# Expert phase: starting values for four handshake semaphores (gather/scatter gating, transpose, evacuation, output accumulate) and the wait targets shifted to match

A Trainium2 kernel in raw Bass, reviewed for correctness before it was run.

## The reference

~~~python
import numpy as np
import jax
import jax.numpy as jnp
def _softmax(x, axis=-1):
    return jax.nn.softmax(x, axis=axis)
def _gelu(x):
    return jax.nn.gelu(x, approximate=True)
def _silu(x):
    return jax.nn.silu(x)
def _sigmoid(x):
    return jax.nn.sigmoid(x)
def _layernorm(x, axis=-1, eps=1e-05):
    m = jnp.mean(x, axis=axis, keepdims=True)
    v = jnp.var(x, axis=axis, keepdims=True)
    return (x - m) / jnp.sqrt(v + eps)
def _scatter_add(tgt, idx, src, axis=0):
    return tgt.at[idx].add(src)
def _segment_sum(src, seg, n):
    return jax.ops.segment_sum(src, seg, n)
kernel_name = 'mk_flamingo_gated_d1_seqx_r4_bc7f53'
def setup_inputs(seed: int=0):
    np.random.seed(seed)
    _w = jnp.asarray
    def _rec_inputs():
        import jax
        import jax.numpy as jnp
        _rk = jax.random.key(seed)
        x = 7.22e-05 + 1 * jax.random.normal(jax.random.fold_in(_rk, 1), (64, 128, 256), jnp.float32)
        _lenS = 128 - jax.random.randint(jax.random.fold_in(_rk, 7), (64,), 0, max(1, 128 // 4) + 1, jnp.int32)
        _lenS2 = 128 - jax.random.randint(jax.random.fold_in(_rk, 8), (64,), 0, max(1, 128 // 4) + 1, jnp.int32)
        _ctx_1024P = jax.random.normal(jax.random.fold_in(_rk, 11), (64, 16, 256), jnp.float32)
        _ctx_1024c = jax.random.dirichlet(jax.random.fold_in(_rk, 511), 0.3 * jnp.ones((16,), jnp.float32), (64, 128))
        _ctx_1024t = jnp.einsum('bsk,bkd->bsd', _ctx_1024c, _ctx_1024P)
        _ctx_1024t = _ctx_1024t * jax.lax.rsqrt(jnp.mean(jnp.square(_ctx_1024t)) + 1e-12) * 0.953939
        ctx_1024 = 4.13588e-05 + 0.999923 * (_ctx_1024t + 0.3 * jax.random.normal(jax.random.fold_in(_rk, 611), (64, 128, 256), jnp.float32))
        _g = jax.random.normal(jax.random.fold_in(_rk, 9001), (2, 1), jnp.float32)
        _g = jnp.sign(_g) * jnp.maximum(jnp.abs(_g), 1.0) + (_g == 0) * 1.0
        g_xattn = _g[0]
        g_ffn = _g[1]
        return (x, ctx_1024, g_xattn, g_ffn)
    x, ctx_1024, g_xattn, g_ffn = _rec_inputs()
    def _L0_xattn_setup():
        import jax, jax.numpy as jnp
        import numpy as np
        B, S, D, H, W = (2, 1024, 256, 16, 16)
        HD = D // H
        key = jax.random.key(seed)
        ks = jax.random.split(key, 10)
        std = 0.02
        mk_w = lambda k: jax.random.normal(k, (D, D), jnp.float32) * std
        mk_b = lambda k: jax.random.normal(k, (D,), jnp.float32) * std
        return {'query': jax.random.normal(ks[0], (B, S, D), jnp.float32), 'kv': jax.random.normal(ks[1], (B, S, D), jnp.float32), 'Wq': mk_w(ks[2]), 'bq': mk_b(ks[3]), 'Wk': mk_w(ks[4]), 'bk': mk_b(ks[5]), 'Wv': mk_w(ks[6]), 'bv': mk_b(ks[7]), 'Wo': mk_w(ks[8]), 'bo': mk_b(ks[9]), 'is_causal': 1}
    _L0_xattn_all = _L0_xattn_setup()
    _L0_xattn_in = {k: v for k, v in _L0_xattn_all.items() if k in ('Wq', 'bq', 'Wk', 'bk', 'Wv', 'bv', 'Wo', 'bo')}
    del _L0_xattn_all
    def _L0_ffn_setup():
        import jax, jax.numpy as jnp
        import numpy as np
        TOP_K = 2
        CAP_FACTOR = 1.25
        MIN_CAPACITY = 4
        key = jax.random.key(seed)
        k1, k2, k3, k4 = jax.random.split(key, 4)
        B, T, C, E = (8, 512, 256, 8)
        x = jax.random.normal(k1, (B, T, C), dtype=jnp.float32)
        w_g = jax.random.normal(k2, (E, C), dtype=jnp.float32) * 0.02
        c_fc = jax.random.normal(k3, (E, C, 4 * C), dtype=jnp.float32) * 0.02
        c_proj = jax.random.normal(k4, (E, 4 * C, C), dtype=jnp.float32) * 0.02
        return {'x': x, 'w_g': w_g, 'c_fc': c_fc, 'c_proj': c_proj}
    _L0_ffn_all = _L0_ffn_setup()
    _L0_ffn_in = {k: v for k, v in _L0_ffn_all.items() if k in ('w_g', 'c_fc', 'c_proj')}
    del _L0_ffn_all
    return {'x': x, 'ctx_1024': ctx_1024, 'g_xattn': g_xattn, 'g_ffn': g_ffn, 'L0_xattn_Wq': _L0_xattn_in['Wq'], 'L0_xattn_bq': _L0_xattn_in['bq'], 'L0_xattn_Wk': _L0_xattn_in['Wk'], 'L0_xattn_bk': _L0_xattn_in['bk'], 'L0_xattn_Wv': _L0_xattn_in['Wv'], 'L0_xattn_bv': _L0_xattn_in['bv'], 'L0_xattn_Wo': _L0_xattn_in['Wo'], 'L0_xattn_bo': _L0_xattn_in['bo'], 'L0_ffn_w_g': _L0_ffn_in['w_g'], 'L0_ffn_c_fc': _L0_ffn_in['c_fc'], 'L0_ffn_c_proj': _L0_ffn_in['c_proj']}
def reference(x, ctx_1024, g_xattn, g_ffn, L0_xattn_Wq, L0_xattn_bq, L0_xattn_Wk, L0_xattn_bk, L0_xattn_Wv, L0_xattn_bv, L0_xattn_Wo, L0_xattn_bo, L0_ffn_w_g, L0_ffn_c_fc, L0_ffn_c_proj):
    import jax
    import jax.numpy as jnp
    def _L0_xattn_ref(query, kv, Wq, bq, Wk, bk, Wv, bv, Wo, bo, is_causal):
        import jax, jax.numpy as jnp
        import numpy as np
        B, S, D, H, W = (2, 1024, 256, 16, 16)
        HD = D // H
        b, s, d = query.shape
        def split_heads(x):
            return x.reshape(b, s, H, HD).transpose(0, 2, 1, 3)
        Q = split_heads(query @ Wq.T + bq)
        K = split_heads(kv @ Wk.T + bk)
        V = split_heads(kv @ Wv.T + bv)
        pad = W - 1
        Kp = jnp.pad(K, ((0, 0), (0, 0), (pad, 0), (0, 0)))
        Vp = jnp.pad(V, ((0, 0), (0, 0), (pad, 0), (0, 0)))
        idx = jnp.arange(s)[:, None] + jnp.arange(W)[None, :]
        Kw = Kp[:, :, idx]
        Vw = Vp[:, :, idx]
        scores = jnp.einsum('bhsd,bhswd->bhsw', Q, Kw) / np.sqrt(HD).astype(np.float32)
        if is_causal:
            mask = jnp.arange(W)[None, :] <= jnp.arange(s)[:, None]
            scores = jnp.where(mask[None, None], scores, -jnp.inf)
        attn = jax.nn.softmax(scores, axis=-1)
        out = jnp.einsum('bhsw,bhswd->bhsd', attn, Vw)
        out = out.transpose(0, 2, 1, 3).reshape(b, s, d)
        return out @ Wo.T + bo
    def _L0_ffn_ref(x, w_g, c_fc, c_proj):
        import jax, jax.numpy as jnp
        import numpy as np
        TOP_K = 2
        CAP_FACTOR = 1.25
        MIN_CAPACITY = 4
        B, T, C = x.shape
        E = w_g.shape[0]
        N = B * T
        capacity = max(MIN_CAPACITY, int(CAP_FACTOR * N * TOP_K / E))
        xf = x.reshape(N, C)
        logits = xf @ w_g.T
        top_logits, top_idx = jax.lax.top_k(logits, TOP_K)
        router_probs = jax.nn.softmax(top_logits, axis=-1)
        oh = jax.nn.one_hot(top_idx, E, dtype=jnp.int32)
        oh_t = oh.transpose(1, 0, 2).reshape(TOP_K * N, E)
        pos = jnp.cumsum(oh_t, axis=0).reshape(TOP_K, N, E).transpose(1, 0, 2)
        rank = jnp.sum((pos - 1) * oh, axis=-1)
        valid = rank < capacity
        probs_masked = router_probs * valid.astype(router_probs.dtype)
        rank_c = jnp.clip(rank, 0, capacity - 1)
        contrib = xf[:, None, :] * valid[..., None].astype(xf.dtype)
        buf = jnp.zeros((E, capacity, C), dtype=xf.dtype).at[top_idx, rank_c].add(contrib)
        h = jnp.einsum('ecd,edf->ecf', buf, c_fc)
        h = jnp.square(jax.nn.relu(h))
        expert_out = jnp.einsum('ecf,efd->ecd', h, c_proj)
        gathered = expert_out[top_idx, rank_c]
        out = jnp.sum(gathered * probs_masked[..., None], axis=1)
        return out.reshape(B, T, C)
    x = x + jnp.tanh(g_xattn[0]) * _L0_xattn_ref(_layernorm(x, axis=-1), ctx_1024, L0_xattn_Wq, L0_xattn_bq, L0_xattn_Wk, L0_xattn_bk, L0_xattn_Wv, L0_xattn_bv, L0_xattn_Wo, L0_xattn_bo, 1)
    x = x + jnp.tanh(g_ffn[0]) * _L0_ffn_ref(_layernorm(x, axis=-1), L0_ffn_w_g, L0_ffn_c_fc, L0_ffn_c_proj)
    return x
_drawn_inputs = setup_inputs
def setup_inputs(seed=0):
    import zlib
    import numpy as np
    out = dict(_drawn_inputs(seed))
    spreads = {}
    factors = {'L0_xattn_Wq': 8.0,
     'L0_xattn_bq': 63.064,
     'L0_xattn_Wk': 8.0,
     'L0_xattn_bk': 64.0,
     'L0_xattn_bv': 8.0,
     'L0_xattn_bo': 3.432}
    for name, (base, spread) in spreads.items():
        noise = np.random.default_rng([zlib.crc32(name.encode()), seed]).standard_normal(out[name].shape)
        drawn = base * np.exp(spread * noise) if base else spread * noise
        out[name] = jnp.asarray(drawn.astype(out[name].dtype))
    for name, factor in factors.items():
        out[name] = (out[name] * factor).astype(out[name].dtype)
    return out
~~~

## The kernel before

This version passed the check below.

Parts that the change does not touch are left out, as marked.

~~~python
from contextlib import ExitStack
import concourse.bass as bass
from concourse import mybir
F32 = mybir.dt.float32
F32R = mybir.dt.float32r
F16 = mybir.dt.float16
BF16 = mybir.dt.bfloat16
I32 = mybir.dt.int32
ALU = mybir.AluOpType
ACT = mybir.ActivationFunctionType
AX = mybir.AxisListType.X
P = 128
B, S, D = 64, 128, 256
N = B * S
H, HD, W = 16, 16, 16
DC = D // P
GB = 4
GT = GB * S
NGROUP = B // GB
V4 = 4
QB = 32
KW = QB + W
SLOT = 64
KPAD = 16
KS = KPAD + S
EPS = 1e-5
E, TOPK, F = 8, 2, 1024
CAP = max(4, int(1.25 * N * TOPK / E))
NSLOT = E * CAP
ST = NSLOT // P
STE = CAP // P
MT = 512
MTE = CAP // MT
SUB = MT // P
FC = F // P
TRASH = P
SPARE = 2 * SUB
NEG = -1.0e30
C_ID, C_BAND, C_VM, C_TRI, C_ONE = 0, 128, 128 + 512, 128 + 512 + 4, 128 + 512 + 4 + 128
C_I128 = C_ONE + 128
C_I160 = C_I128 + 128
C_TOK = C_I160 + ST
C_E8 = C_TOK + TOPK * B
C_PB = C_E8 + E
C_END = C_PB + 1
# ... lines 46 to 49 left out
def build_kernel(nc, x, ctxT, gx, gf, wqT, bq, wkT, bk, wvT, bv, woP, bo, wgT, w1, w2, consts, out):
    ctx = ExitStack()
    with ctx:
        def sb(name, shape, dt=F32):
            return ctx.enter_context(nc.sbuf_tensor(name, shape, dt))
        def sem(name):
            return ctx.enter_context(nc.semaphore(name))
        xn_rows = nc.dram_tensor("xn_rows", [N + TRASH, D], F32, kind="Internal").ap()
        cst = sb("cst", [P, C_END])
        ident = cst[:, C_ID:C_ID + P]
        vmask = cst[:, C_VM:C_VM + V4]
        tok_id = cst[:, C_TOK:C_TOK + TOPK * B]
# ... lines 62 to 68 left out
        def sa(name, shape, dt=F32):
            return att.enter_context(nc.sbuf_tensor(name, shape, dt))
        def pa(name, shape, dt=F32):
            return att.enter_context(nc.psum_tensor(name, shape, dt))
# ... lines 73 to 140 left out
        def isint(k):
            return isinstance(k, int)
        def valid(k, r, lag):
            return not isint(k) or (8 * k + r - lag >= 0 and 8 * k + r - lag < B)
        LAGS = 3
        def schedule(eng, step):
# ... lines 147 to 153 left out
        def has_next(k, r):
            return not isint(k) or 8 * k + r < B - 4
        block = att.enter_context(nc.Block())
        @block.sync
        def _(sp):
# ... lines 159 to 183 left out
            def step(k, r):
                g = (r // 4) % 2
                if r % 4 == 0 and (not isint(k) or 8 * k + r < B - 8):
                    nxt = (2 * k + r // 4 + 2) % NGROUP
                    sp.wait_ge(xn_done, gcnt(k, r))
# ... lines 189 to 193 left out
                if valid(k, r, 2):
# ... lines 195 to 199 left out
                    sp.dma_start(xn_rows[bass.ds(row, S), :], xn2[:, b]).then_inc(xn2_out[b], 16)
                if r % 4 == 3 and has_next(k, r):
                    shift_v(k, r + 4)
            schedule(sp, step)
# ... lines 204 to 211 left out
        def _(pool):
# ... lines 213 to 224 left out
            def add_xb(k, r):
                g = (r // 4) % 2
                pool.wait_ge(x_in[g], 16 * (k + r // 8 + 1))
                pool.tensor_tensor(xb[:, g], xg[:, g], gbo[:, :].unsqueeze(1).to_broadcast([P, GB, D]), ALU.add).then_inc(xb_done, 1)
            def rstd_in(k, r):
                pool.wait_ge(dve_ln, gcnt(k, r, 2))
                pool.tensor_tensor(var_e[:, :], mv[:, :, 1], eps_t[:, :], ALU.add).then_inc(var_done, 1)
                pool.wait_ge(var_done, gcnt(k, r))
                pool.tensor_tensor(rstd[:, :], var_e[:, :], mhalf[:, 0:GB], ALU.pow).then_inc(rstd_done, 1)
# ... lines 234 to 237 left out
            def step(k, r):
                if has_next(k, r):
                    if r % 4 == 0:
                        split_c(k, r + 4)
                    if r % 4 == 2:
                        if not isint(k) or r >= 4:
                            pool.wait_ge(x1_done, cnt(k, r - 3))
                        add_xb(k, r + 4)
                if valid(k, r, 2):
                    pool.wait_ge(st2_done, cnt(k, r - 2, 2))
                    pool.tensor_tensor(var_e2[:, :], mv2[:, 1:2], eps_t[:, 0:1], ALU.add).then_inc(var2_done, 1)
                    pool.wait_ge(var2_done, cnt(k, r - 2))
                    pool.tensor_tensor(rstd2[:, :], var_e2[:, :], mhalf[:, 0:1], ALU.pow).then_inc(rstd2_done, 1)
                if r % 4 == 3 and has_next(k, r) and (not isint(k) or 8 * k + r < B - 8):
                    rstd_in(k, r + 5)
            schedule(pool, step)
        @block.scalar
        def _(act):
            act.wait_ge(bias_in, 16 * 6)
            act.activation(gtanh[:, :], gates[:, :], ACT.Tanh).then_inc(init_act, 1)
            act.wait_ge(weights_in, 16 * 5)
            act.activation(w_hl[:, :, 0], w_raw[:, :], ACT.Copy).then_inc(init_act, 1)
            act.activation(bv_hl[:, 0], bv_raw[:, :], ACT.Copy).then_inc(init_act, 1)
            def prep(k, r, part):
                g = (r // 4) % 2
                if part == 0:
                    act.wait_ge(c_in[g], 16 * (k + r // 8 + 1))
                    if not isint(k) or r >= 4:
                        act.wait_ge(v_ps, gcnt(k, r - 4))
                    act.activation(c_hl[:, 0], cg[:, g], ACT.Copy).then_inc(c_hi, 1)
                    act.wait_ge(xT_ps, gcnt(k, r))
                    act.activation(xT_hl[:, 0], ps_g[:, :, :], ACT.Copy).then_inc(xT_hi, 1)
                if part == 1:
                    act.wait_ge(q_ps, gcnt(k, r))
                    if not isint(k) or r >= 4:
                        act.wait_ge(qd_done, gcnt(k, r - 4))
                    for c in range(DC):
# ... lines 275 to 284 left out
                if part == 3:
                    act.wait_ge(v_ps, gcnt(k, r))
                    act.activation(vw[:, g, 1, 0], ps_g[:, :, :].rearrange("p a (b d) -> p (a b) d", d=D), ACT.Copy).then_inc(v_hi, 1)
            def k_first(k, r):
                return isint(k) and k == 0 and r < 8
            for part in range(4):
                prep(0, 0, part)
            def step(k, r):
# ... lines 293 to 296 left out
                if valid(k, r, 1):
                    act.wait_ge(pT_ps, cnt(k, r - 1))
                    act.activation(pT[:, 0], ps_p[:, :, :].rearrange("p a (b n) -> p (a b) n", n=P), ACT.Copy).then_inc(pT_hi, 1)
                if valid(k, r, 2):
                    act.wait_ge(oT_ps, cnt(k, r - 2))
                    act.activation(oT[:, :, :, :], ps_o[0:64, :].rearrange("p (q v s) -> p v q s", q=4, v=V4), ACT.Copy).then_inc(oT_done, 1)
                if valid(k, r, 3):
                    act.wait_ge(x2T_ps, cnt(k, r - 3))
                    act.activation(x2T[:, :, :], ps_m[:, D:2 * D].rearrange("p (c n) -> p c n", c=DC), ACT.Copy).then_inc(x2T_done, 1)
                if has_next(k, r):
                    prep(k, r + 4, r % 4)
            schedule(act, step)
        @block.tensor
        def _(pe):
            def prep(k, r, part):
                g = (r // 4) % 2
                if part == 0:
                    pe.wait_ge(xn_done, gcnt(k, r))
                    if not isint(k) or r >= 4:
                        pe.wait_ge(v_hi, gcnt(k, r - 4))
                        pe.wait_ge(v_lo, gcnt(k, r - 4))
                    for c in range(DC):
                        for b in range(GB):
                            i = pe.transpose(ps_g[:, c, b * P:(b + 1) * P], xn[:, b, c * P:(c + 1) * P], ident)
                    i.then_inc(xT_ps, 1)
                if part in (1, 2):
# ... lines 323 to 358 left out
            def scores(k, r):
                g, b = (r // 4) % 2, r % 4
                if b == 0:
                    pe.wait_ge(qd_done, gcnt(k, r))
                    pe.wait_ge(k_hi, gcnt(k, r))
                    pe.wait_ge(k_lo, gcnt(k, r))
                if not isint(k) or r >= 1:
                    pe.wait_ge(s_sub, cnt(k, r - 1))
                if not isint(k) or r >= 2:
                    pe.wait_ge(rinv_done, cnt(k, r - 2))
                if not isint(k) or r >= 4:
                    pe.wait_ge(lg_done, cnt(k, r - 4))
                for half in range(2):
# ... lines 372 to 375 left out
                    for par in range(2):
                        for c in range(DC):
                            for j in range(2):
                                qb = 2 * j + par
                                for a, w in ((0, 0), (0, 1), (1, 0)):
                                    blk = b * 4 + qb
                                    i = pe.matmul(bank[:, par * 4 + c * 2 + j, 0:KW], qd[rows, g, a, c, blk].rearrange("p v s -> p (v s)"),
                                                  kT[rows, g, w, c, b, qb * QB:qb * QB + KW],
                                                  start=False, stop=(par == 1 and c == 1 and j == 1 and a == 1))
                i.then_inc(s_ps, 1)
            def turn_p(k, r):
                pe.wait_ge(e_done, cnt(k, r))
                if not isint(k) or r >= 1:
                    pe.wait_ge(o_done, cnt(k, r - 1))
                for n in range(8):
                    i = pe.transpose(ps_p[:, n // 4, (n % 4) * P:(n % 4 + 1) * P],
                                     es[:, r % 2, 2 * n:2 * n + 2].rearrange("p a s -> p (a s)"), ident)
                i.then_inc(pT_ps, 1)
            def turn_o(k, r):
                o = osb[:, :, :].rearrange("p (j a h c) d -> p j a (h c d)", j=2, h=2, a=2)
                for qb in range(4):
                    i = pe.transpose(ps_o[0:64, qb * P:(qb + 1) * P], o[:, qb // 2, qb % 2], ident)
                i.then_inc(oT_ps, 1)
            def heads_out(k, r):
# ... lines 400 to 403 left out
                pe.wait_ge(pT_lo, cnt(k, r))
                if not isint(k) or k * 8 + r < B - 1:
                    pe.wait_ge(s_sub, cnt(k, r + 1))
                else:
                    pe.wait_ge(rinv_done, cnt(k, r - 1))
                for j in range(2):
                    rows = slice(64 * j, 64 * j + 64)
                    for n in range(8):
# ... lines 412 to 414 left out
                        for a, w in ((0, 0), (0, 1), (1, 0)):
                            pe.matmul(ps_p[:, j, m * 64:(m + 1) * 64], pT[rows, a, n], vw[rows, g, par, w, b, d0:d0 + 64],
                                      start=(a == 0 and w == 0), stop=(a == 1))
                        for a in range(2):
                            i = pe.matmul(ps_s[:, j, m * SLOT + KW:m * SLOT + KW + 1], pT[rows, a, n], one_h[rows, :],
                                          start=(a == 0), stop=(a == 1))
                i.then_inc(o_ps, 1)
            def project_o(k, r):
                pe.wait_ge(oT_done, cnt(k, r))
                if not isint(k) or r >= 1:
                    pe.wait_ge(x2T_done, cnt(k, r - 1))
                for v in range(V4):
                    i = pe.matmul(ps_m[:, 0:D], oT[:, v].rearrange("p q s -> p (q s)"), wo_sb[:, v], start=(v == 0), stop=(v == V4 - 1))
                i.then_inc(y_ps, 1)
            def turn_x2(k, r):
                for c in range(DC):
                    i = pe.transpose(ps_m[:, D + c * P:D + (c + 1) * P], xn2[:, r % 2, c * P:(c + 1) * P], ident)
                i.then_inc(x2T_ps, 1)
            def route(k, r):
                pe.wait_ge(x2T_done, cnt(k, r))
                if not isint(k) or r >= 1:
                    pe.wait_ge(lg_done, cnt(k, r - 1))
                for c in range(DC):
# ... lines 438 to 463 left out
        def _(dve):
# ... lines 465 to 469 left out
            dve.wait_ge(const_in, 16)
            dve.tensor_copy(identb[:, :], ident)
            dve.tensor_copy(bandb[:, :], cst[:, C_BAND:C_BAND + 512]).then_inc(init_dve, 1)
            dve.wait_ge(init_act, 3)
# ... lines 474 to 485 left out
            def norm_out(k, r):
                g = (r // 4) % 2
                dve.wait_ge(rstd_done, gcnt(k, r))
                if not isint(k) or r >= 4:
                    dve.wait_ge(xT_ps, gcnt(k, r - 4))
                for b in range(GB):
                    i = dve.tensor_scalar(xn[:, b], xg[:, g, b], mv[:, b, 0:1], rstd[:, b:b + 1], ALU.subtract, ALU.mult)
                i.then_inc(xn_done, 1)
            def prep(k, r, part):
# ... lines 495 to 499 left out
                if part == 1:
                    dve.wait_ge(q_hi, gcnt(k, r))
                    for c in range(DC):
                        i = dve.scalar_tensor_tensor(out=q_hl[:, 1, c], in0=ps_g[:, c], scalar=bqk[:, 0, c:c + 1], in1=q_hl[:, 0, c],
                                                     op0=ALU.add, op1=ALU.subtract)
                    i.then_inc(q_lo, 1)
                    dve.wait_ge(q_lo, gcnt(k, r))
# ... lines 507 to 510 left out
                if part == 2:
                    dve.wait_ge(k_hi, gcnt(k, r))
                    for c in range(DC):
                        i = dve.scalar_tensor_tensor(out=kT[:, g, 1, c, :, KPAD:KS], in0=ps_g[:, c].rearrange("p (b s) -> p b s", b=GB),
                                                     scalar=bqk[:, 1, c:c + 1], in1=kT[:, g, 0, c, :, KPAD:KS],
                                                     op0=ALU.add, op1=ALU.subtract)
                    i.then_inc(k_lo, 1)
                if part == 3:
# ... lines 519 to 529 left out
            def soft(k, r):
# ... lines 531 to 533 left out
                dve.wait_ge(mx_done, cnt(k, r))
                if r >= 2 or not isint(k):
                    dve.wait_ge(pT_ps, cnt(k, r - 2))
                else:
# ... lines 538 to 543 left out
            def take_o(k, r):
                dve.wait_ge(o_ps, cnt(k, r))
                if not isint(k) or r >= 1:
                    dve.wait_ge(o_done, cnt(k, r - 1))
                dve.reciprocal(rinv[:, :, :], ps_s[:, :, :].rearrange("p j (n s) -> p j n s", s=SLOT)[:, :, :, KW]).then_inc(rinv_done, 1)
                dve.wait_ge(rinv_done, cnt(k, r))
                if not isint(k) or r >= 1:
                    dve.wait_ge(oT_ps, cnt(k, r - 1))
                o = ps_p[:, :, :].rearrange("p a (n d) -> p (a n) d", d=64)
# ... lines 553 to 557 left out
            def residual(k, r):
                b, g = r % 2, (r // 4) % 2
                dve.wait_ge(y_ps, cnt(k, r))
                dve.wait_ge(xb_done, gcnt(k, r))
                if not isint(k) or r >= 2:
                    dve.wait_ge(x1_out[b], 16 * (4 * k + r // 2))
                dve.scalar_tensor_tensor(out=x1[:, b], in0=ps_m[:, 0:D], scalar=gtanh[:, 0:1], in1=xb[:, g, r % 4],
                                         op0=ALU.mult, op1=ALU.add).then_inc(x1_done, 1)
                dve.wait_ge(x1_done, cnt(k, r))
                dve.bn_stats(stat2[:, :], x1[:, b]).then_inc(st2_done, 1)
            def aggregate2(k, r):
                dve.bn_aggr(mv2[:, :], stat2[:, :]).then_inc(st2_done, 1)
            def norm2(k, r):
                b = r % 2
                dve.wait_ge(rstd2_done, cnt(k, r))
                if not isint(k) or r >= 2:
                    dve.wait_ge(xn2_out[b], 16 * (4 * k + r // 2))
                    dve.wait_ge(x2T_ps, cnt(k, r - 2))
# ... lines 576 to 579 left out
            def step(k, r):
# ... lines 581 to 593 left out
                if valid(k, r, 3):
                    keep_logits(k, r - 3)
                ahead = r % 4 == 3 and has_next(k, r) and (not isint(k) or 8 * k + r < B - 8)
                if ahead:
                    norm_in(k, r + 5)
# ... lines 599 to 607 left out
def route_and_experts(nc, ctx, cst, gtanh, logits, xn_rows, w1, w2, out):
    def sb(name, shape, dt=F32):
        return ctx.enter_context(nc.sbuf_tensor(name, shape, dt))
    def sem(name):
        return ctx.enter_context(nc.semaphore(name))
    ident = cst[:, C_ID:C_ID + P]
    KT = TOPK * B
    idx_all = sb("idx_all", [P, ST + SPARE], I32)
    p_all = sb("p_all", [P, ST + SPARE])
    w_raw = sb("we_raw", [P, 2, DC * F])
    w_hl = sb("we_hl", [P, 2, 2, 2, DC * F], F32R)
    NPIECE = 8
    PIECE = 2 * DC * F // NPIECE
# ... lines 621 to 626 left out
    def piece(t, n):
        return t.rearrange("p l n -> p (l n)")[:, n * PIECE:(n + 1) * PIECE]
    def split_hi(act, buf, n):
        return act.activation(piece(w_hl[:, buf, 0], n), piece(w_raw[:, :], n), ACT.Copy)
    def split_lo(eng, buf, n):
        return eng.tensor_tensor(piece(w_hl[:, buf, 1], n), piece(w_raw[:, :], n), piece(w_hl[:, buf, 0], n).bitcast(F32), ALU.subtract)
    with ExitStack() as rt:
        def sr(name, shape, dt=F32):
            return rt.enter_context(nc.sbuf_tensor(name, shape, dt))
# ... lines 636 to 651 left out
        NB = 4
        at_row = sr("at_row", [P, NB, P])
        at_col = sr("at_col", [P, NB, 2 * ST])
        ps_pre = rt.enter_context(nc.psum_tensor("ps_pre", [P, 2, 512], F32))
        ps_tot = rt.enter_context(nc.psum_tensor("ps_tot", [P, 2, 512], F32))
        ps_tab = rt.enter_context(nc.psum_tensor("ps_tab", [P, 512], F32))
# ... lines 658 to 660 left out
        def bc(ap):
            return ap.unsqueeze(2).to_broadcast([P, B, E])
        block = rt.enter_context(nc.Block())
        @block.sync
# ... lines 665 to 679 left out
        def _(dve):
# ... lines 681 to 685 left out
            iota = cst[:, C_E8:C_E8 + E].unsqueeze(1).to_broadcast([P, B, E])
            then(dve.tensor_scalar(io8[:, :], cst[:, C_E8:C_E8 + E], float(E), None, ALU.add))
            src = logits[:, :, :]
            for k in range(TOPK):
                then(dve.tensor_reduce(top[:, k], src, AX, ALU.max))
                then(dve.tensor_tensor(tmp[:, :, :], src, bc(top[:, k]), ALU.is_equal))
                then(dve.scalar_tensor_tensor(out=tmp[:, :, :], in0=tmp[:, :, :], scalar=-float(E),
                                              in1=io8[:, :].unsqueeze(1).to_broadcast([P, B, E]), op0=ALU.mult, op1=ALU.add))
                then(dve.tensor_reduce(eid[:, k], tmp[:, :, :], AX, ALU.min))
                then(dve.tensor_tensor(oh[:, k], iota, bc(eid[:, k]), ALU.is_equal))
                if k == 0:
                    then(dve.scalar_tensor_tensor(out=lg2[:, :, :], in0=oh[:, 0], scalar=-3.0e38, in1=src, op0=ALU.mult, op1=ALU.add))
                    src = lg2[:, :, :]
            dve.tensor_tensor(dlt[:, :], top[:, 1], top[:, 0], ALU.subtract).then_inc(dlt_done, 1)
            dve.wait_ge(exp_done, 1)
            then(dve.tensor_scalar(den[:, :], ex[:, :], 1.0, None, ALU.add))
            then(dve.reciprocal(inv[:, :], den[:, :]))
            then(dve.tensor_scalar(prob[:, 0], inv[:, :], gtanh[:, 1:2], None, ALU.mult))
# ... lines 704 to 708 left out
            while d < KT:
                b = sc[n % 2]
                dve.tensor_copy(b[:, 0:d], a[:, 0:d])
                then(dve.tensor_tensor(b[:, d:KT], a[:, d:KT], a[:, 0:KT - d], ALU.add))
                a, d, n = b, 2 * d, n + 1
            b = sc[n % 2]
            then(dve.tensor_tensor(b[:, :, :], a[:, :, :], tot[:, :, :], ALU.subtract))
            flat = b[:, :, :].rearrange("p t e -> p (t e)")
            then(dve.tensor_tensor(flat, ps_pre[:, :, :].rearrange("p a b -> p (a b)"), flat, ALU.add))
            then(dve.tensor_tensor(b[:, :, :], b[:, :, :], oh[:, :, :, :].rearrange("p k t e -> p (k t) e"), ALU.mult))
            then(dve.tensor_reduce(rank[:, :], b[:, :, :], AX, ALU.add))
            then(dve.tensor_scalar(valid_t[:, :], rank[:, :], float(CAP), None, ALU.is_lt))
            then(dve.scalar_tensor_tensor(out=slot_f[:, :], in0=eid[:, :, :].rearrange("p k t -> p (k t)"), scalar=float(CAP), in1=rank[:, :],
                                          op0=ALU.mult, op1=ALU.add))
            then(dve.tensor_copy(slot_i[:, :], slot_f[:, :]))
            dve.tensor_scalar(hi_i[:, :], slot_i[:, :], 7, None, ALU.arith_shift_right)
            then(dve.tensor_scalar(lo_i[:, :], slot_i[:, :], P - 1, None, ALU.bitwise_and))
            dve.tensor_copy(hi_f[:, :], hi_i[:, :])
            then(dve.tensor_copy(lo_f[:, :], lo_i[:, :]))
            then(dve.scalar_tensor_tensor(out=hi_f[:, :], in0=hi_f[:, :], scalar=1.0, in1=valid_t[:, :], op0=ALU.add, op1=ALU.mult))
            dve.tensor_scalar(hi_f[:, :], hi_f[:, :], -1.0, None, ALU.add)
            dve.tensor_tensor(tokv[:, :], cst[:, C_TOK:C_TOK + KT], lo_f[:, :], ALU.subtract)
            then(dve.tensor_tensor(pval[:, :], prob[:, :, :].rearrange("p k t -> p (k t)"), valid_t[:, :], ALU.mult))
            def hot(t, j):
                dve.tensor_scalar(at_row[:, j], cst[:, C_I128:C_I128 + P], lo_f[:, bass.ds(t, 1)], None, ALU.is_equal)
                dve.tensor_scalar(at_col[:, j, 0:ST], cst[:, C_I160:C_I160 + ST], hi_f[:, bass.ds(t, 1)], tokv[:, bass.ds(t, 1)],
                                  ALU.is_equal, ALU.mult)
                dve.tensor_scalar(at_col[:, j, ST:2 * ST], cst[:, C_I160:C_I160 + ST], hi_f[:, bass.ds(t, 1)], pval[:, bass.ds(t, 1)],
                                  ALU.is_equal, ALU.mult).then_inc(hot_done, 1)
            for j in range(NB):
# ... lines 739 to 741 left out
                    dve.wait_ge(hot_used, NB * q - NB + j + 1)
                    hot(NB * q + j, j)
            dve.wait_ge(table_ps, 1)
            dve.tensor_copy(p_all[:, 0:ST], ps_tab[:, ST:2 * ST])
            dve.memset(p_all[:, ST:ST + SPARE], 0.0)
            dve.tensor_scalar(idx_all[:, 0:ST], ps_tab[:, 0:ST], cst[:, C_PB:C_PB + 1], None, ALU.add)
            dve.tensor_copy(idx_all[:, ST:ST + SPARE], cst[:, C_PB:C_PB + 1].to_broadcast([P, SPARE]))
        @block.tensor
        def _(pe):
            pe.wait_ge(dlt_done, 1)
            for k in range(TOPK):
                rows = oh[:, k].rearrange("p t e -> p (t e)")
                pe.matmul(ps_pre[:, k], cst[:, C_TRI:C_TRI + P], rows, start=True, stop=True)
                i = pe.matmul(ps_tot[:, k], cst[:, C_ONE:C_ONE + P], rows, start=True, stop=True)
            i.then_inc(sums_ps, 1)
            def place(n, j, first, last):
                pe.wait_ge(hot_done, n)
                return pe.matmul(ps_tab[:, 0:2 * ST], at_row[:, j], at_col[:, j], start=first, stop=last)
            for j in range(NB):
                place(j + 1, j, j == 0, False).then_inc(hot_used, 1)
            with pe.Fori(1, KT // NB - 1) as q:
                for j in range(NB):
                    place(NB * q + j + 1, j, False, False).then_inc(hot_used, 1)
            for j in range(NB):
                i = place(KT - NB + j + 1, j, False, j == NB - 1)
            i.then_inc(table_ps, 1)
    RM = 2 * MTE
    idx_st = sb("idx_st", [P, RM, SUB], I32)
    p_st = sb("p_st", [P, RM, SUB])
    rows_in = sb("rows_in", [P, 2, SUB, D])
    xT = sb("xe_T", [P, 2, 2, DC, MT], F32R)
    r_sb = sb("r_sb", [P, 2, MT])
    sq_sb = sb("sq_sb", [P, 2, MT])
    HR = 4
    h_hl = sb("h_hl", [P, HR, 2, MT], F32R)
    y_sb = sb("y_sb", [P, 2, SUB, D])
    ps_x = ctx.enter_context(nc.psum_tensor("pe_x", [P, DC, 512], F32))
    ps_h = ctx.enter_context(nc.psum_tensor("pe_h", [P, 2, 512], F32))
    ps_y = ctx.enter_context(nc.psum_tensor("pe_y", [P, SUB, 512], F32))
    gate_t = sb("gate_t", [P, 1])
    staged, gate_done = sem("staged"), sem("gate_done")
    g_in = [sem(f"g_in{i}") for i in range(2)]
    xe_ps, xe_hi, xe_lo = sem("xe_ps"), sem("xe_hi"), sem("xe_lo")
    h_ps, relu_done, sq_done, h_hi, h_lo, g2_done = sem("h_ps"), sem("relu_done"), sem("sq_done"), sem("h_hi"), sem("h_lo"), sem("g2_done")
    ye_ps, ye_sb, y_out = sem("ye_ps"), sem("ye_sb"), sem("y_out")
    def mc(k, r):
        return k * RM + (r + 1)
    def nch(k, r, f):
        return k * (RM * FC) + (r * FC + f + 1)
    def later(k, r, n):
        return k, r + n
    block = ctx.enter_context(nc.Block())
    @block.sync
    def _(sp):
        with sp.Fori(0, E // 2) as k:
            for h in range(2):
                sp.wait_ge(w_hi, (2 * k + h + 1) * NPIECE)
                sp.wait_ge(w_lo, (2 * k + h + 1) * NPIECE)
                load_weights(sp, (2 * k + h + 1) % E)
        sp.wait_ge(raw_in, 32 * (E + 1))
    @block.gpsimd
    def _(pool):
        def gate(k, r, n):
            if not (isinstance(k, int) and r == 0 and n == 0):
                pool.wait_ge(gate_done, k * (5 * RM) + 5 * r + n)
            pool.tensor_tensor(gate_t[:, :], ident[:, 0:1], ident[:, 0:1], ALU.add).then_inc(gate_done, 1)
        def gather(k, r, first=False):
            b = r % 2
            pool.wait_ge(staged, mc(k, r))
            if not first:
                pool.wait_ge(xe_ps, mc(k, r) - 2)
                gate(k, r - 1, 0)
            for s in range(SUB):
                pool.indirect_dma_start(rows_in[:, b, s], None, xn_rows,
                                        bass.IndirectOffsetOnAxis(ap=idx_st[:, r % RM, s:s + 1], axis=0)).then_inc(g_in[b], 16)
        def scatter(k, r):
            for s in range(SUB):
                pool.wait_ge(ye_sb, 4 * mc(k, r) - 3 + s)
                pool.wait_ge(y_out, 64 * mc(k, r) - 64 + 16 * s)
                gate(k, r, s + 1)
                pool.indirect_dma_start(out, bass.IndirectOffsetOnAxis(ap=idx_st[:, r % RM, s:s + 1], axis=0),
                                        y_sb[:, r % 2, s], None, compute_op=ALU.add).then_inc(y_out, 16)
        gather(0, 0, True)
        with pool.Fori(0, E // 2) as k:
            for r in range(RM):
                gather(k, r + 1)
                if r % MTE in (1, 2):
                    for n in range(4):
                        m = (r % MTE - 1) * 4 + n
                        pool.wait_ge(w_hi, (2 * k + r // MTE + 1) * NPIECE + m + 1)
                        split_lo(pool, 1 - r // MTE, m).then_inc(w_lo, 1)
                scatter(k, r)
        pool.wait_ge(y_out, 16 * ST)
        pool.wait_ge(g_in[0], 64 * (NSLOT // MT // 2 + 1))
        pool.wait_ge(g_in[1], 64 * (NSLOT // MT // 2))
    @block.scalar
    def _(act):
        def x_hi(k, r):
            act.wait_ge(xe_ps, mc(k, r))
            act.activation(xT[:, r % 2, 0], ps_x[:, :, :], ACT.Copy).then_inc(xe_hi, 1)
        def evac(k, r):
            for s in range(SUB):
                if s < SUB - 1:
                    act.wait_ge(ye_ps, (SUB - 1) * (mc(k, r) - 1) + s + 1)
                else:
                    act.wait_ge(g2_done, nch(k, r, FC - 1))
                act.activation(y_sb[:, r % 2, s], ps_y[:, s, 0:D], ACT.Copy, scale=p_st[:, r, s:s + 1]).then_inc(ye_sb, 1)
        x_hi(0, 0)
        with act.Fori(0, E // 2) as k:
            for r in range(RM):
                for f in range(FC):
                    n = r * FC + f
                    if f == 2 and r > 0:
                        if r > 1:
                            act.wait_ge(y_out, 64 * mc(k, r - 3))
                        else:
                            act.wait_ge(y_out, 64 * RM * k)
                        evac(k, r - 1)
                    act.wait_ge(h_ps, nch(k, r, f))
                    if n >= 2:
                        act.wait_ge(sq_done, nch(k, r, f) - 2)
                    act.activation(r_sb[:, f % 2], ps_h[:, f % 2], ACT.Relu).then_inc(relu_done, 1)
                    act.wait_ge(relu_done, nch(k, r, f))
                    if n >= HR:
                        act.wait_ge(g2_done, nch(k, r, f) - HR)
                    act.activation(h_hl[:, f % HR, 0], r_sb[:, f % 2], ACT.Square).then_inc(h_hi, 1)
                    if f == 5:
                        x_hi(k, r + 1)
                    if r % MTE == 1:
                        if f == 0:
                            act.wait_ge(raw_in, 32 * (2 * k + r // MTE + 2))
                        split_hi(act, 1 - r // MTE, f).then_inc(w_hi, 1)
            act.wait_ge(y_out, 64 * mc(k, RM - 3))
            evac(k, RM - 1)
    @block.tensor
    def _(pe):
        def turn(k, r):
            b = r % 2
            pe.wait_ge(g_in[b], 64 * (MTE * k + r // 2 + 1))
            if not (isinstance(k, int) and r == 0):
                pe.wait_ge(xe_lo, mc(k, r) - 1)
            for c in range(DC):
                for s in range(SUB):
                    i = pe.transpose(ps_x[:, c, s * P:(s + 1) * P], rows_in[:, b, s, c * P:(c + 1) * P], ident)
            i.then_inc(xe_ps, 1)
        def first_layer(k, r, f):
            e = r // MTE
            if f == 0:
                pe.wait_ge(xe_hi, mc(k, r))
                pe.wait_ge(xe_lo, mc(k, r))
                if r % MTE == 0:
                    pe.wait_ge(w_hi, (2 * k + e + 1) * NPIECE)
                    pe.wait_ge(w_lo, (2 * k + e + 1) * NPIECE)
            if r * FC + f >= 2:
                pe.wait_ge(relu_done, nch(k, r, f) - 2)
            n = 0
            for c in range(DC):
                for w, a in ((0, 0), (0, 1), (1, 0)):
                    i = pe.matmul(ps_h[:, f % 2], w_hl[:, e, w, 0, c * F + f * P:c * F + (f + 1) * P], xT[:, r % 2, a, c],
                                  start=(n == 0), stop=(n == 3 * DC - 1))
                    n += 1
            i.then_inc(h_ps, 1)
        def second_layer(k, r, f):
            e = r // MTE
            pe.wait_ge(h_hi, nch(k, r, f))
            pe.wait_ge(h_lo, nch(k, r, f))
            for s in range(SUB):
                if f == 0 and r > 0:
                    pe.wait_ge(ye_sb, 4 * mc(k, r - 1) - 3 + s)
                if f == 0 and r == 0 and s == 0:
                    pe.wait_ge(ye_sb, 4 * RM * k)
                for a, w in ((0, 0), (0, 1), (1, 0)):
                    i = pe.matmul(ps_y[:, s, 0:D], h_hl[:, f % HR, a, s * P:(s + 1) * P], w_hl[:, e, w, 1, f * D:(f + 1) * D],
                                  start=(f == 0 and a == 0 and w == 0), stop=(f == FC - 1 and a == 1))
                if f == FC - 1 and s < SUB - 1:
                    i.then_inc(ye_ps, 1)
            i.then_inc(g2_done, 1)
        LAG = 2
        turn(0, 0)
        with pe.Fori(0, E // 2) as k:
            for r in range(RM):
                for f in range(FC):
                    first_layer(k, r, f)
                    if f == 4:
                        turn(k, r + 1)
                    n = r * FC + f - LAG
                    if n >= 0:
                        second_layer(k, n // FC, n % FC)
            for n in range(RM * FC - LAG, RM * FC):
                second_layer(k, n // FC, n % FC)
    @block.vector
    def _(dve):
        def stage(k, r):
            dve.tensor_copy(p_st[:, r % RM], p_all[:, bass.ds((k * RM + r) * SUB, SUB)])
            dve.tensor_copy(idx_st[:, r % RM], idx_all[:, bass.ds((k * RM + r) * SUB, SUB)]).then_inc(staged, 1)
        def x_lo(k, r):
            dve.wait_ge(xe_hi, mc(k, r))
            dve.tensor_tensor(xT[:, r % 2, 1], ps_x[:, :, :], xT[:, r % 2, 0].bitcast(F32), ALU.subtract).then_inc(xe_lo, 1)
        stage(0, 0)
        stage(0, 1)
        x_lo(0, 0)
        with dve.Fori(0, E // 2) as k:
            for r in range(RM):
                for f in range(FC):
                    n = r * FC + f
                    dve.wait_ge(relu_done, nch(k, r, f))
                    dve.tensor_tensor(sq_sb[:, f % 2], r_sb[:, f % 2], r_sb[:, f % 2], ALU.mult).then_inc(sq_done, 1)
                    dve.wait_ge(sq_done, nch(k, r, f))
                    dve.wait_ge(h_hi, nch(k, r, f))
                    dve.tensor_tensor(h_hl[:, f % HR, 1], sq_sb[:, f % 2], h_hl[:, f % HR, 0].bitcast(F32), ALU.subtract).then_inc(h_lo, 1)
                    if f == 3:
                        stage(k, r + 2)
                    if f == 5:
                        x_lo(k, r + 1)
def pack_constants():
    import numpy as np
    c = np.zeros((P, C_END), np.float32)
    p = np.arange(P)
    c[:, C_ID:C_ID + P] = np.eye(P)
    q = p % QB
    for half_block in range(8):
        par, j = half_block // 4, half_block % 2
        qb = 2 * j + par
        k = np.arange(KW)
# ... lines 966 to 972 left out
    c[:, C_I128:C_I128 + P] = p[None]
    c[:, C_I160:C_I160 + ST] = np.arange(ST)[None]
    c[:, C_TOK:C_TOK + TOPK * B] = (np.arange(TOPK * B)[None] % B) * S + p[:, None] - N
    c[:, C_E8:C_E8 + E] = np.arange(E)[None]
    c[:, C_PB] = p + N
    return c
def kernel(x, ctx_1024, g_xattn, g_ffn, L0_xattn_Wq, L0_xattn_bq, L0_xattn_Wk, L0_xattn_bk, L0_xattn_Wv, L0_xattn_bv,
           L0_xattn_Wo, L0_xattn_bo, L0_ffn_w_g, L0_ffn_c_fc, L0_ffn_c_proj):
# ... lines 981 to 983 left out
    def lay(a, *steps):
        a = np.asarray(a)
        for kind, how in steps:
            a = a.reshape(how) if kind == "reshape" else a.transpose(how)
        return np.ascontiguousarray(a)
    arrays = {
        "x": lay(x, ("reshape", (N, D))),
# ... lines 991 to 1007 left out
    args = [nc.dram_tensor(f"in_{n}", a.shape, mybir.dt.from_np(a.dtype), kind="ExternalInput").ap() for n, a in arrays.items()]
    args.append(nc.dram_tensor("out_rows", (N + TRASH, D), F32, kind="ExternalOutput").ap())
    build_kernel(nc, *args)
    r = run_bass_kernel_spmd(nc, [{f"in_{n}": a for n, a in arrays.items()}], core_ids=[0])
    return r.results[0]["out_rows"][:N].reshape(B, S, D)
~~~

## The change

The expert loop is a hardware loop, and in its first trip several waits on `xe_ps`, `ye_sb`, `y_out` and `gate_done` had a target of zero. The change gives each semaphore a starting increment from a small instruction on the engine that normally feeds it: `X0 = 1` from a PE transpose and an ACT copy, `Y0 = 16` and one `gate_done` count from Pool adds. Every target on these semaphores moves up by the same amount. Each wait in the loop then has a real increment behind it, and the steady-state schedule stays as it was.

~~~diff
--- before.py
+++ after.py
@@ -783,14 +783,13 @@
     g_in = [sem(f"g_in{i}") for i in range(2)]
     xe_ps, xe_hi, xe_lo = sem("xe_ps"), sem("xe_hi"), sem("xe_lo")
     h_ps, relu_done, sq_done, h_hi, h_lo, g2_done = sem("h_ps"), sem("relu_done"), sem("sq_done"), sem("h_hi"), sem("h_lo"), sem("g2_done")
     ye_ps, ye_sb, y_out = sem("ye_ps"), sem("ye_sb"), sem("y_out")
+    X0, Y0 = 1, 16
     def mc(k, r):
         return k * RM + (r + 1)
     def nch(k, r, f):
         return k * (RM * FC) + (r * FC + f + 1)
-    def later(k, r, n):
-        return k, r + n
     block = ctx.enter_context(nc.Block())
     @block.sync
     def _(sp):
         with sp.Fori(0, E // 2) as k:
@@ -801,27 +800,29 @@
         sp.wait_ge(raw_in, 32 * (E + 1))
     @block.gpsimd
     def _(pool):
         def gate(k, r, n):
-            if not (isinstance(k, int) and r == 0 and n == 0):
-                pool.wait_ge(gate_done, k * (5 * RM) + 5 * r + n)
+            pool.wait_ge(gate_done, k * (5 * RM) + 5 * r + n + 1)
             pool.tensor_tensor(gate_t[:, :], ident[:, 0:1], ident[:, 0:1], ALU.add).then_inc(gate_done, 1)
         def gather(k, r, first=False):
             b = r % 2
             pool.wait_ge(staged, mc(k, r))
             if not first:
-                pool.wait_ge(xe_ps, mc(k, r) - 2)
+                pool.wait_ge(xe_ps, X0 + mc(k, r) - 2)
                 gate(k, r - 1, 0)
             for s in range(SUB):
                 pool.indirect_dma_start(rows_in[:, b, s], None, xn_rows,
                                         bass.IndirectOffsetOnAxis(ap=idx_st[:, r % RM, s:s + 1], axis=0)).then_inc(g_in[b], 16)
         def scatter(k, r):
             for s in range(SUB):
-                pool.wait_ge(ye_sb, 4 * mc(k, r) - 3 + s)
-                pool.wait_ge(y_out, 64 * mc(k, r) - 64 + 16 * s)
+                pool.wait_ge(ye_sb, X0 + 4 * mc(k, r) - 3 + s)
+                pool.wait_ge(y_out, Y0 + 64 * mc(k, r) - 64 + 16 * s)
                 gate(k, r, s + 1)
                 pool.indirect_dma_start(out, bass.IndirectOffsetOnAxis(ap=idx_st[:, r % RM, s:s + 1], axis=0),
                                         y_sb[:, r % 2, s], None, compute_op=ALU.add).then_inc(y_out, 16)
+        pool.tensor_tensor(gate_t[:, :], ident[:, 0:1], ident[:, 0:1], ALU.add).then_inc(gate_done, 1)
+        pool.wait_ge(gate_done, 1)
+        pool.tensor_tensor(gate_t[:, :], ident[:, 0:1], ident[:, 0:1], ALU.add).then_inc(y_out, Y0)
         gather(0, 0, True)
         with pool.Fori(0, E // 2) as k:
             for r in range(RM):
                 gather(k, r + 1)
@@ -830,33 +831,34 @@
                         m = (r % MTE - 1) * 4 + n
                         pool.wait_ge(w_hi, (2 * k + r // MTE + 1) * NPIECE + m + 1)
                         split_lo(pool, 1 - r // MTE, m).then_inc(w_lo, 1)
                 scatter(k, r)
-        pool.wait_ge(y_out, 16 * ST)
+        pool.wait_ge(y_out, Y0 + 16 * ST)
         pool.wait_ge(g_in[0], 64 * (NSLOT // MT // 2 + 1))
         pool.wait_ge(g_in[1], 64 * (NSLOT // MT // 2))
     @block.scalar
     def _(act):
         def x_hi(k, r):
-            act.wait_ge(xe_ps, mc(k, r))
+            act.wait_ge(xe_ps, X0 + mc(k, r))
             act.activation(xT[:, r % 2, 0], ps_x[:, :, :], ACT.Copy).then_inc(xe_hi, 1)
         def evac(k, r):
             for s in range(SUB):
                 if s < SUB - 1:
                     act.wait_ge(ye_ps, (SUB - 1) * (mc(k, r) - 1) + s + 1)
                 else:
                     act.wait_ge(g2_done, nch(k, r, FC - 1))
                 act.activation(y_sb[:, r % 2, s], ps_y[:, s, 0:D], ACT.Copy, scale=p_st[:, r, s:s + 1]).then_inc(ye_sb, 1)
+        act.activation(y_sb[:, 0, 0, 0:1], ident[:, 0:1], ACT.Copy).then_inc(ye_sb, X0)
         x_hi(0, 0)
         with act.Fori(0, E // 2) as k:
             for r in range(RM):
                 for f in range(FC):
                     n = r * FC + f
                     if f == 2 and r > 0:
                         if r > 1:
-                            act.wait_ge(y_out, 64 * mc(k, r - 3))
+                            act.wait_ge(y_out, Y0 + 64 * mc(k, r - 3))
                         else:
-                            act.wait_ge(y_out, 64 * RM * k)
+                            act.wait_ge(y_out, Y0 + k * (64 * RM))
                         evac(k, r - 1)
                     act.wait_ge(h_ps, nch(k, r, f))
                     if n >= 2:
                         act.wait_ge(sq_done, nch(k, r, f) - 2)
@@ -870,9 +872,9 @@
                     if r % MTE == 1:
                         if f == 0:
                             act.wait_ge(raw_in, 32 * (2 * k + r // MTE + 2))
                         split_hi(act, 1 - r // MTE, f).then_inc(w_hi, 1)
-            act.wait_ge(y_out, 64 * mc(k, RM - 3))
+            act.wait_ge(y_out, Y0 + 64 * mc(k, RM - 3))
             evac(k, RM - 1)
     @block.tensor
     def _(pe):
         def turn(k, r):
@@ -906,18 +908,19 @@
             pe.wait_ge(h_hi, nch(k, r, f))
             pe.wait_ge(h_lo, nch(k, r, f))
             for s in range(SUB):
                 if f == 0 and r > 0:
-                    pe.wait_ge(ye_sb, 4 * mc(k, r - 1) - 3 + s)
+                    pe.wait_ge(ye_sb, X0 + 4 * mc(k, r - 1) - 3 + s)
                 if f == 0 and r == 0 and s == 0:
-                    pe.wait_ge(ye_sb, 4 * RM * k)
+                    pe.wait_ge(ye_sb, X0 + k * (4 * RM))
                 for a, w in ((0, 0), (0, 1), (1, 0)):
                     i = pe.matmul(ps_y[:, s, 0:D], h_hl[:, f % HR, a, s * P:(s + 1) * P], w_hl[:, e, w, 1, f * D:(f + 1) * D],
                                   start=(f == 0 and a == 0 and w == 0), stop=(f == FC - 1 and a == 1))
                 if f == FC - 1 and s < SUB - 1:
                     i.then_inc(ye_ps, 1)
             i.then_inc(g2_done, 1)
         LAG = 2
+        pe.transpose(ps_h[:, 0, 0:P], ident, ident).then_inc(xe_ps, X0)
         turn(0, 0)
         with pe.Fori(0, E // 2) as k:
             for r in range(RM):
                 for f in range(FC):
~~~

## The check

The check is the build for the chip, then a run in the instruction-level simulator with its race detector on. The run must end, and the outputs must be finite and agree with the reference within bounds. The ways it can end:

A. it passes
B. a data race: two accesses to the same memory (SBUF, PSUM or DRAM) that nothing orders, a PSUM bank conflict among them
C. a semaphore race: a wait that different increments can meet, or an increment or clear that is not ordered with a wait and can change what the wait sees
D. deadlock or hang: instructions wait on each other for ever, whether the build finds the cycle, the simulator stops, or the run times out
E. NaN or inf turns up in an output or on the way
F. wrong values: finite, but they differ from the reference by more than the check allows
G. a read of memory that was never written or still holds another tile's data, or an access out of bounds
H. the build refuses the kernel: no space, an operand or instruction that the hardware rules do not allow, or a check of the builder such as low-precision accumulation
I. the chip stops the program with an error

## The review, before the run

Sizes used: CAP = 2560, MTE = 5, RM = 10, SUB = 4, ST = 160, and four trips of k.

**gate_t and gate_done (Pool).** `gate_done` is waited on only inside `gate` and once in the new prologue. Its sole job is to order one write of `gate_t` after the previous one. The new prologue makes two writes:
- P1 writes `gate_t` and increments `gate_done`.
- After `pool.wait_ge(gate_done, 1)`, P2 writes `gate_t` again with `.then_inc(y_out, Y0)`.

The next write is `gate(0,0,0)`, inside `gather(k, 1)`. On trip 0 its target is `0 + 0 + 0 + 1 = 1`, which P1 already meets. P2 does not raise `gate_done`.

The other Pool waits between P2 and that gate are:
- `staged >= 1` and `staged >= 2`, raised by DVE with no wait on Pool;
- `xe_ps >= X0 + 2 - 2 = 1`, met by the PE starting transpose alone, so it does not pull in `turn(0,0)` or the gathers.

The first Pool wait on `y_out` is in `scatter(0,0)`, after that gate. P2 and `gate(0,0,0)` therefore write the same 128×1 words with only Pool program order between them. The four gather DMAs in between are issued, but nothing here waits for P2 to finish.

The code puts a wait between P1 and P2, and between every later pair of gates, so its own convention treats this order as needing a semaphore. The Trainium skill's GPSIMD page says completion gates what waits on the semaphore and does not hold back the next Pool instruction. Both writes cover the same partitions and nothing reads the value, so results would survive. A detector that asks for a semaphore would still report write against write. Later gates are safe: `gate(0,0,1)` waits for 2, and trip k starts at 50k + 1.

**y_out.** The start is 16, then 64 per r. `scatter(0,0)` waits 16, 32, 48, 64, and each target is met only after the previous scatter. ACT waits 16 at r=1 and r=2, then 80 at r=3, the end of `scatter(0,0)`, before `y_sb[:,0]` is rewritten. The final wait is 16 + 2560 = 2576, which matches the total. The first scatter waits for P2, so the Pool and DMA increments are ordered. A compute instruction adding 16 to a DMA semaphore is unusual, and the skill's DMA page wants that semaphore at 0 at first DMA use. This is a smaller risk of a refusal or a semaphore complaint.

**ye_sb.** The ACT start gives 1 and each evac gives 4. PE waits 1 + 40k at r=0 and `1 + 4r - 3 + s` for r>0 on trip 0. Scatter waits 2, 3, 4, 5 for r=0. All users are shifted. The starting write to `y_sb[:, 0, 0, 0:1]` precedes evac(0,0) through ye_sb, PE's second layer, ye_ps and ACT.

**xe_ps.** The start is 1, and `turn(0,0)` makes it 2. `x_hi(0,0)` waits 2, so it cannot read `ps_x` early. `gather(k, r)` needs the transpose two steps back, as before. No user is left unshifted.

**ps_h start.** The transpose writes bank 0 of `ps_h`. `first_layer(0,0,0)` waits `xe_hi`, which follows `xe_ps >= 2`, and begins with start=True. ACT reads only after `h_ps`. There is no bank conflict or stale sum.

**Initialised reads and shapes.** `ident` was loaded in an earlier block and was already read here by Pool and PE. The out shapes are [P,1] and [P,P] in fp32. `later` has no user in this function.

**Deadlock.** Each start is unconditional; ACT, PE and Pool issue theirs before any loop wait on them. P2 waits only for P1.

**Numerics.** Data paths are unchanged. The one overwritten column of `y_sb` is fully rewritten.

Least trusted place: the second starting add on `gate_t`, whose completion goes to `y_out` while the next writer checks `gate_done`.

A 0.30, B 0.51, C 0.07, D 0.02, E 0.01, F 0.01, G 0.01, H 0.06, I 0.01
Forecast: B

## The result

The version failed with a data race.

~~~text
RaceCondition: Single-core race (core 0)
WRITE(gate_t) without proper synchronization with prior op WRITE(gate_t) which is Pool instruction #214, but this WRITE is only synchronized with Pool instructions through #213.
Prior Instruction I-4778 :  PL TensorTensor out=[dt.float32@gate_t_set:[[1, 128], [1, 1]]] in=[dt.float32@cst_set:[[1325, 128], [1, 1]], dt.float32@cst_set:[[1325, 128], [1, 1]]] op=AluOpType.add  update:S[y_out]+=16
Current Instruction I-4810 :  PL TensorTensor wait:S[gate_done]>=R[Pool_tmp_4807] out=[dt.float32@gate_t_set:[[1, 128], [1, 1]]] in=[dt.float32@cst_set:[[1325, 128], [1, 1]], dt.float32@cst_set:[[1325, 128], [1, 1]]] op=AluOpType.add  update:S[gate_done]++1
~~~

## The repair

A later version passed the same check. Against the failing version:

~~~diff
--- before.py
+++ after.py
@@ -772,114 +772,116 @@
     xT = sb("xe_T", [P, 2, 2, DC, MT], F32R)
     r_sb = sb("r_sb", [P, 2, MT])
     sq_sb = sb("sq_sb", [P, 2, MT])
     HR = 4
     h_hl = sb("h_hl", [P, HR, 2, MT], F32R)
     y_sb = sb("y_sb", [P, 2, SUB, D])
     ps_x = ctx.enter_context(nc.psum_tensor("pe_x", [P, DC, 512], F32))
     ps_h = ctx.enter_context(nc.psum_tensor("pe_h", [P, 2, 512], F32))
     ps_y = ctx.enter_context(nc.psum_tensor("pe_y", [P, SUB, 512], F32))
-    gate_t = sb("gate_t", [P, 1])
+    gate_t = sb("gate_t", [P, 3])
     staged, gate_done = sem("staged"), sem("gate_done")
     g_in = [sem(f"g_in{i}") for i in range(2)]
     xe_ps, xe_hi, xe_lo = sem("xe_ps"), sem("xe_hi"), sem("xe_lo")
     h_ps, relu_done, sq_done, h_hi, h_lo, g2_done = sem("h_ps"), sem("relu_done"), sem("sq_done"), sem("h_hi"), sem("h_lo"), sem("g2_done")
     ye_ps, ye_sb, y_out = sem("ye_ps"), sem("ye_sb"), sem("y_out")
-    X0, Y0 = 1, 16
+    X0 = 1
+    GATES = 5 * RM + 1
     def mc(k, r):
         return k * RM + (r + 1)
     def nch(k, r, f):
         return k * (RM * FC) + (r * FC + f + 1)
     block = ctx.enter_context(nc.Block())
     @block.sync
     def _(sp):
         with sp.Fori(0, E // 2) as k:
             for h in range(2):
                 sp.wait_ge(w_hi, (2 * k + h + 1) * NPIECE)
                 sp.wait_ge(w_lo, (2 * k + h + 1) * NPIECE)
                 load_weights(sp, (2 * k + h + 1) % E)
         sp.wait_ge(raw_in, 32 * (E + 1))
     @block.gpsimd
     def _(pool):
         def gate(k, r, n):
-            pool.wait_ge(gate_done, k * (5 * RM) + 5 * r + n + 1)
-            pool.tensor_tensor(gate_t[:, :], ident[:, 0:1], ident[:, 0:1], ALU.add).then_inc(gate_done, 1)
+            pool.wait_ge(gate_done, k * GATES + (5 * r + n + 1))
+            pool.tensor_tensor(gate_t[:, 0:1], ident[:, 0:1], ident[:, 0:1], ALU.add).then_inc(gate_done, 1)
         def gather(k, r, first=False):
             b = r % 2
             pool.wait_ge(staged, mc(k, r))
             if not first:
                 pool.wait_ge(xe_ps, X0 + mc(k, r) - 2)
                 gate(k, r - 1, 0)
             for s in range(SUB):
                 pool.indirect_dma_start(rows_in[:, b, s], None, xn_rows,
                                         bass.IndirectOffsetOnAxis(ap=idx_st[:, r % RM, s:s + 1], axis=0)).then_inc(g_in[b], 16)
         def scatter(k, r):
             for s in range(SUB):
                 pool.wait_ge(ye_sb, X0 + 4 * mc(k, r) - 3 + s)
-                pool.wait_ge(y_out, Y0 + 64 * mc(k, r) - 64 + 16 * s)
+                if r > 0 or s > 0:
+                    pool.wait_ge(y_out, 64 * mc(k, r) - 64 + 16 * s)
                 gate(k, r, s + 1)
                 pool.indirect_dma_start(out, bass.IndirectOffsetOnAxis(ap=idx_st[:, r % RM, s:s + 1], axis=0),
                                         y_sb[:, r % 2, s], None, compute_op=ALU.add).then_inc(y_out, 16)
-        pool.tensor_tensor(gate_t[:, :], ident[:, 0:1], ident[:, 0:1], ALU.add).then_inc(gate_done, 1)
-        pool.wait_ge(gate_done, 1)
-        pool.tensor_tensor(gate_t[:, :], ident[:, 0:1], ident[:, 0:1], ALU.add).then_inc(y_out, Y0)
+        pool.tensor_tensor(gate_t[:, 0:1], ident[:, 0:1], ident[:, 0:1], ALU.add).then_inc(gate_done, 1)
         gather(0, 0, True)
         with pool.Fori(0, E // 2) as k:
             for r in range(RM):
                 gather(k, r + 1)
                 if r % MTE in (1, 2):
                     for n in range(4):
                         m = (r % MTE - 1) * 4 + n
                         pool.wait_ge(w_hi, (2 * k + r // MTE + 1) * NPIECE + m + 1)
                         split_lo(pool, 1 - r // MTE, m).then_inc(w_lo, 1)
                 scatter(k, r)
-        pool.wait_ge(y_out, Y0 + 16 * ST)
+            pool.wait_ge(y_out, 64 * mc(k, RM - 1))
+            gate(k, RM, 0)
+        pool.wait_ge(y_out, 16 * ST)
         pool.wait_ge(g_in[0], 64 * (NSLOT // MT // 2 + 1))
         pool.wait_ge(g_in[1], 64 * (NSLOT // MT // 2))
     @block.scalar
     def _(act):
         def x_hi(k, r):
             act.wait_ge(xe_ps, X0 + mc(k, r))
             act.activation(xT[:, r % 2, 0], ps_x[:, :, :], ACT.Copy).then_inc(xe_hi, 1)
         def evac(k, r):
             for s in range(SUB):
                 if s < SUB - 1:
                     act.wait_ge(ye_ps, (SUB - 1) * (mc(k, r) - 1) + s + 1)
                 else:
                     act.wait_ge(g2_done, nch(k, r, FC - 1))
                 act.activation(y_sb[:, r % 2, s], ps_y[:, s, 0:D], ACT.Copy, scale=p_st[:, r, s:s + 1]).then_inc(ye_sb, 1)
-        act.activation(y_sb[:, 0, 0, 0:1], ident[:, 0:1], ACT.Copy).then_inc(ye_sb, X0)
+        act.activation(gate_t[:, 2:3], ident[:, 0:1], ACT.Copy).then_inc(ye_sb, X0)
         x_hi(0, 0)
         with act.Fori(0, E // 2) as k:
             for r in range(RM):
                 for f in range(FC):
                     n = r * FC + f
                     if f == 2 and r > 0:
                         if r > 1:
-                            act.wait_ge(y_out, Y0 + 64 * mc(k, r - 3))
+                            act.wait_ge(y_out, 64 * mc(k, r - 3))
                         else:
-                            act.wait_ge(y_out, Y0 + k * (64 * RM))
+                            act.wait_ge(gate_done, X0 + k * GATES)
                         evac(k, r - 1)
                     act.wait_ge(h_ps, nch(k, r, f))
                     if n >= 2:
                         act.wait_ge(sq_done, nch(k, r, f) - 2)
                     act.activation(r_sb[:, f % 2], ps_h[:, f % 2], ACT.Relu).then_inc(relu_done, 1)
                     act.wait_ge(relu_done, nch(k, r, f))
                     if n >= HR:
                         act.wait_ge(g2_done, nch(k, r, f) - HR)
                     act.activation(h_hl[:, f % HR, 0], r_sb[:, f % 2], ACT.Square).then_inc(h_hi, 1)
                     if f == 5:
                         x_hi(k, r + 1)
                     if r % MTE == 1:
                         if f == 0:
                             act.wait_ge(raw_in, 32 * (2 * k + r // MTE + 2))
                         split_hi(act, 1 - r // MTE, f).then_inc(w_hi, 1)
-            act.wait_ge(y_out, Y0 + 64 * mc(k, RM - 3))
+            act.wait_ge(y_out, 64 * mc(k, RM - 3))
             evac(k, RM - 1)
     @block.tensor
     def _(pe):
         def turn(k, r):
             b = r % 2
             pe.wait_ge(g_in[b], 64 * (MTE * k + r // 2 + 1))
             if not (isinstance(k, int) and r == 0):
                 pe.wait_ge(xe_lo, mc(k, r) - 1)
             for c in range(DC):
~~~

## Which parts matter

Each of these was run through the same check:

- only the part of the repair at lines 781 to 781 (from `gate_t = sb("gate_t", [P, 1])`) of the failing version: was refused by the build ("AssertionError: tensor_tensor free size mismatch: AP[0] has 3 elements per partition, AP[1] has 1 elements per partition /   line 1013, in kernel: build_kernel(nc, *args) /   line 607, in build_kernel: route_and_experts(nc, ctx, cst, gtanh, logits, xn_rows, w1, w2, out)")
- only the part of the repair at lines 818 to 818 (from `pool.wait_ge(y_out, Y0 + 64 * mc(k, r) - 64 + 16 * s)`) of the failing version: failed with a data race, as before
- only the part of the repair at lines 822 to 835 (from `pool.tensor_tensor(gate_t[:, :], ident[:, 0:1], ident[:, 0:1], ALU.add`) of the failing version: deadlocked ("DeadlockException: Deadlock detected! / simulate(): machine quiescent with 12 timeline(s) still parked — deadlock: /   core 0 I-4762: parked on SemWait { wait: SyncWait { sync_type: semaphore, id: 160, ant_name: Some("w_hi"), wait_mode: sem_ge_reg, wait_value: None, wait_reg: Some("SP_tmp_4759") }, receive_overhead_ns: 0 }")
- only the part of the repair at lines 850 to 850 (from `act.activation(y_sb[:, 0, 0, 0:1], ident[:, 0:1], ACT.Copy).then_inc(y`) of the failing version: was refused by the build ("IndexError: slice (Some(2), Some(3), None) for dimension 1 is out of range [0, 1] for [128, 1] /   line 1013, in kernel: build_kernel(nc, *args) /   line 607, in build_kernel: route_and_experts(nc, ctx, cst, gtanh, logits, xn_rows, w1, w2, out)")
- the repair without its part at lines 781 to 781 (from `gate_t = sb("gate_t", [P, 1])`) of the failing version: was refused by the build ("IndexError: slice (Some(2), Some(3), None) for dimension 1 is out of range [0, 1] for [128, 1] /   line 1015, in kernel: build_kernel(nc, *args) /   line 607, in build_kernel: route_and_experts(nc, ctx, cst, gtanh, logits, xn_rows, w1, w2, out)")
- the repair without its part at lines 850 to 850 (from `act.activation(y_sb[:, 0, 0, 0:1], ident[:, 0:1], ACT.Copy).then_inc(y`) of the failing version: passed the check

## Why

The fault is in the Pool prologue that the change added:

- P1: `pool.tensor_tensor(gate_t[:, :], ...).then_inc(gate_done, 1)`
- `pool.wait_ge(gate_done, 1)`
- P2: `pool.tensor_tensor(gate_t[:, :], ...).then_inc(y_out, Y0)`

Both adds write `gate_t`, but P2 reports its completion on `y_out` only. The next writer of `gate_t` is `gate(k, 0, 0)`, reached through `gather(k, 1)`. In trip 0 its target is `0 + 0 + 0 + 1 = 1`, which P1 alone supplies.

The other waits on the way do not cover P2. `staged` is raised by DVE. The `xe_ps` target is `X0 + 2 - 2 = 1`, met by the PE starting transpose. The first Pool wait on `y_out` stands in `scatter(0, 0)`, after this gate.

The tool message matches. The prior write carries `update:S[y_out]+=16`, which only P2 does, and it is Pool instruction #214. The current write waits on `gate_done` through a register, so it is in the loop, and it is "only synchronized with Pool instructions through #213". By reading, #213 is P1. Only the first gate of trip 0 fits. Every later gate follows it on `gate_done`, and from `scatter(0, 0)` on Pool has also waited for `y_out >= 16`.

The repair removes P2 together with its increment of 16. Every Pool write of `gate_t` now increments `gate_done`, and each next one waits for the full count. The start gives 1 and each trip gives `GATES = 51`: 50 gates plus the new `gate(k, RM, 0)`. From the second trip on, a trip's first target, 51k + 1, is met only by the last gate of the trip before. This is a real ordering, not a silenced check.

Without P2, the targets that included `Y0` have to change too. The run of lines 822 to 835 alone shows this: it deadlocked. In code order, Pool in `scatter(0, 0)` first meets `ye_sb >= X0 + 4 - 3 + 0 = 2`, then `y_out >= Y0 = 16`. ACT at r = 1, f = 2 meets `y_out >= 16` before `evac(0, 0)`. The start gives `ye_sb` only 1, so Pool waits for ACT's evac, while ACT waits for a `y_out` that only Pool's scatter can now raise. The printed SP wait on `w_hi` is downstream by reading, since ACT stops partway through raising that count.

The repair therefore skips the first `y_out` wait of each trip (`if r > 0 or s > 0`). It closes each trip with `pool.wait_ge(y_out, 64 * mc(k, RM - 1))` and a gate. ACT at r = 1 then waits on `gate_done >= X0 + k * GATES`, which from the second trip on implies that all earlier scatters have landed. Line 818 alone left the data race, because P2 was still there.

Moving ACT's starting write from `y_sb` to `gate_t[:, 2:3]` has nothing to do with the fault: the repair without line 850 passed. Widening `gate_t` to three columns serves that move. Alone, it was refused for a free size mismatch. The repair without it was refused because column 2 did not exist. Leaving out both was not run.

For this race alone, a smaller change would keep P2 and add `pool.wait_ge(y_out, Y0)` right after it, or let P2 write a separate tile (not run). Either would leave `y_out` at 16 before its first DMA, against the rule the review cites that a DMA semaphore be 0 at first use. The evidence does not settle whether a compute increment of 16 on `y_out`, which DMAs also raise, would pass every other check.

## On a chip

To this race, probably only the checker objects: both adds write the same value, `ident + ident`, to the same 128×1 words, and no code shown reads `gate_t`. The Trainium skill's GPSIMD Engine Reference says that completion of a Pool instruction does not hold back the next one, but also that each core starts the next one after finishing its own share. Both adds give each core the same partitions, so nothing shown makes the missing semaphore order change a result. No chip run is shown.

## The review in hindsight

The review named the fault and its letter. The deciding step was to treat `gate_t` as a buffer in its own right and list its writers with the semaphore each one raises: "P2 does not raise `gate_done`", while `gate(0,0,0)` has a target of 1 "which P1 already meets".

It then closed the ways of escape by counting the other Pool waits in between. `staged` comes from DVE, `xe_ps >= 1` comes from the PE start, and the first `y_out` wait in `scatter(0,0)` comes after the gate. The tool's two instructions are the pair it named.

It kept 0.30 for a pass; it had noted that results would survive and that the report depended on a detector that asks for a semaphore. The neighbouring code, with a wait between every other pair of gates, was the sign against that. Its finding that the `y_sb` starting write is harmless agrees with the repair that passed without line 850.

## What to carry to other kernels

When a dummy instruction is added only to raise a semaphore, check its output as well: off TensorE, the next writer of the same bytes must be ordered after it, by a wait that covers it (directly or through a chain of waits) or an explicit drain, even on the same engine and even if nobody reads the value. A wait satisfied by the write before it does not cover it. When a starting increment is removed, change every target that included it in the same edit. Here, removing the increment while the targets in `scatter` and on ACT still included it turned the race into a deadlock.
